# A change to a kernel

A Trainium2 kernel in raw Bass for eight cores. Each change is traced through the code before it is run; then its result is given, and at the end why.

## The kernel

This version passes the check below. Parts that the changes do not touch are left out, as marked.

~~~python
from contextlib import ExitStack
import numpy as np
import concourse.bass as bass
from concourse import mybir
ALU = mybir.AluOpType
ACT = mybir.ActivationFunctionType
AX_X = mybir.AxisListType.X
F32 = mybir.dt.float32
F32R = mybir.dt.float32r
BF16 = mybir.dt.bfloat16
I32 = mybir.dt.int32
CORES = 8
P = 128
HEADS = 16
EPS = 1e-5
BLOCK = 32
M_BITS = 3
EXPONENT = 0x7F800000
TINY = 2.0 ** -126
MAGIC = 1.5 * 2.0 ** (23 - M_BITS)
def at_least(eng, sem, value):
    if value > 0:
        eng.wait_ge(sem, value)
def xattn_ffn(nc, x, ctx_t, bias, wq, wk, wv, wp, proj_b, w_fc, b_fc, w_proj, b_proj, out, b_scratch):
    S, D = x.shape
    KEYS = ctx_t.shape[1]
    F = w_fc.shape[0]
    DC, FC = D // P, F // P
    HD = D // HEADS
    HG = P // HD
    G = HEADS // HG
    GK = HG * KEYS
    HH = HEADS // 2
    SC = HEADS * KEYS
    HK = HH * KEYS
    NPT = -(-HK // P)
    PR = -(-HK // NPT)
    STARTS = [min(c * PR, HK - PR) for c in range(NPT)]
    PIECES = [[c for c in range(NPT) if (STARTS[c] + PR > GK) == bool(part)] for part in range(2)]
    VD = HD + 1
    GV = HG * VD
    FIRST_HEAD = [STARTS[c] // KEYS for c in range(NPT)]
    HEADS_IN = [(STARTS[c] + PR - 1) // KEYS - FIRST_HEAD[c] + 1 for c in range(NPT)]
    HV = max(HEADS_IN)
    TILES = S // P
    QT = 4
    NB, XB = F // BLOCK, D // BLOCK
    B_FC, B_PROJ, B_OUT, BS = 0, F // D, F // D + 1, F // D + 2
    BR = BS * D // P
    WCH = F // D
    WCHUNKS = 2 * (F // (WCH * P))
    assert TILES == 2 * QT and G == 4 and WCH == 4 and HG * HD == P and WCHUNKS == 8
    stack = ExitStack()
    with stack:
        def sb(name, shape, dt):
            return stack.enter_context(nc.sbuf_tensor(name, shape, dt))
        def sem(name):
            return stack.enter_context(nc.semaphore(name))
        def by_block(ap, n):
            return ap.rearrange("p (n k) -> p n k", n=n)
        def spread(ap, n, k):
            return ap.unsqueeze(2).to_broadcast([P, n, k])
# ... lines 63 to 66 left out
        wp_hi = sb("wp_hi", [P, DC, D], F32R)
# ... lines 68 to 96 left out
        rz = sb("rz", [P, HEADS], F32)
        eps = sb("eps", [P, 2], F32)
        neg_half = sb("neg_half", [P, 2], F32)
        neg_one = sb("neg_one", [P, 1], F32)
        table_probe = sb("table_probe", [P, 1], F32)
        hid = sb("hid", [P, 2, F], F32)
        hq = sb("hq", [P, 2, F], BF16)
        st2 = sb("st2", [P, TILES, 6], F32)
        mv2 = sb("mv2", [P, TILES, 2], F32)
        ve2 = sb("ve2", [P, TILES], F32)
        rs2 = sb("rs2", [P, TILES], F32)
        nm2 = sb("nm2", [P, TILES], F32)
        nmr2 = sb("nmr2", [P, TILES], F32)
        xam = sb("xam", [P, 2, XB], F32)
        xex = sb("xex", [P, 2, XB], I32)
        xmag = sb("xmag", [P, 2, XB], F32)
        ham = sb("ham", [P, NB], F32)
        hexp = ham[:].bitcast(I32)
        hmag = sb("hmag", [P, 2, NB], F32)
        raw_fc = wfc_t[:].rearrange("p f a b -> p (f a b)").bitcast(F32).rearrange("p (r d) -> p r d", r=2 * DC)
        raw_pj = wpj_t[:].rearrange("p a b -> p (a b)").bitcast(F32).rearrange("p (r d) -> p r d", r=2 * DC)
        wk_raw, wv_raw = raw_fc[:, 0:DC, :], raw_fc[:, DC:, :]
        wq_raw, wp_raw = raw_pj[:, 0:DC, :], raw_pj[:, DC:, :]
# ... lines 120 to 124 left out
        xn2 = xn[:, 0:2, :]
# ... lines 126 to 128 left out
        psum = stack.enter_context(nc.psum_tensor("psum", [P, 8 * 512], F32))
        banks = psum[:].rearrange("p (b n) -> p b n", b=8)
        bank = [banks[:, b, :] for b in range(8)]
        TP_BANKS, AV_BANK, TO_BANK, PJ_BANK = (5, 4), 6, 4, 5
        K_BANK, V_BANK = 4, 6
        T1_BANKS = (0, 1, 2, 3, 4, 5, 6, 7)
        U_PAIRS, AM_BANK = ((0, 1), (2, 3), (6, 7)), 5
        D_BANKS, T4_BANKS = (4,) * (TILES - 2) + (2, 4), (3, 0)
        T3_BANKS = (0, 0) + (4,) * (TILES - 2)
        ham_late = bank[AM_BANK][:, 0:NB]
        xam_late = bank[AM_BANK][:, NB:NB + XB]
        av = banks[:, AV_BANK:AV_BANK + 2, 0:2 * GV].rearrange("p b (h v) -> p b h v", v=VD)
        ident_zero, ident_ready, zeroed = sem("ident_zero"), sem("ident_ready"), sem("zeroed")
        x_loaded = [sem(f"x_loaded{t}") for t in range(TILES)]
        wq_loaded = [sem(f"wq_loaded{i}") for i in range(2)]
        wk_loaded, wv_loaded, wp_loaded = sem("wk_loaded"), sem("wv_loaded"), sem("wp_loaded")
        ctx_loaded, b_loaded = sem("ctx_loaded"), sem("b_loaded")
        b_hi_ready, b_rest_ready, b_mid_ready = sem("b_hi_ready"), sem("b_rest_ready"), sem("b_mid_ready")
        ones_ready, pick_zeroed = sem("ones_ready"), sem("pick_zeroed")
# ... lines 148 to 151 left out
        wp_hi_ready, wp_lo_ready = sem("wp_hi_ready"), sem("wp_lo_ready")
        k_done, keys_hi_ready, keys_lo_ready = sem("k_done"), sem("keys_hi_ready"), sem("keys_lo_ready")
        v_done, v_rows_ready = sem("v_done"), sem("v_rows_ready")
        ln1_stats, ln1_moments, ln1_ve, ln1_rstd = sem("ln1_stats"), sem("ln1_moments"), sem("ln1_ve"), sem("ln1_rstd")
        xn_ready, t1_done, xn_hi_ready, xn_lo_ready = sem("xn_ready"), sem("t1_done"), sem("xn_hi_ready"), sem("xn_lo_ready")
# ... lines 157 to 163 left out
        wchunk_amax, wchunk_exp, wchunk_mag = sem("wchunk_amax"), sem("wchunk_exp"), sem("wchunk_mag")
        wchunk_sum, wchunk_q = sem("wchunk_sum"), sem("wchunk_q")
        wchunk_out = [[sem(f"wchunk_out{i}_{hf}") for hf in range(2)] for i in range(2)]
        ln2_stats, ln2_moments, ln2_ve, ln2_rstd = sem("ln2_stats"), sem("ln2_moments"), sem("ln2_ve"), sem("ln2_rstd")
        ln2_scales = sem("ln2_scales")
        xn2_ready, x_amax, x_exp, x_mag = sem("xn2_ready"), sem("x_amax"), sem("x_exp"), sem("x_mag")
        x_sum_pool = sem("x_sum_pool")
        x_sum, xq_ready, t3_done, xq_t_ready = sem("x_sum"), sem("xq_ready"), sem("t3_done"), sem("xq_t_ready")
        u_done, gelu_ready = sem("u_done"), sem("gelu_ready")
        h_amax, h_exp, h_mag, h_sum = sem("h_amax"), sem("h_exp"), sem("h_mag"), sem("h_sum")
# ... lines 174 to 176 left out
        Q_AT = {0: (0, 1), 1: (2, 3)}
        WQ_AT = {0: 2, 1: 3, 2: 4, 3: 5, 4: 6, 5: 7}
        NORM_AT = {3: 0, 4: 1, 5: 2, 6: 3}
        PREP_AT = {4: 0, 5: 1, 6: 2, 7: 3}
        T3_AT = {5: 0, 6: 1}
        WARM_UP = (48, 44, 20)
        DVE_X, AM_FIRST = 3, 2
        def u_pair(t, hf):
            first = U_PAIRS[(2 * t + hf) % 3][0]
            return banks[:, first:first + 2, :].rearrange("p b n -> p (b n)")
        def u_bank(t, k):
            return bank[U_PAIRS[(2 * t + k // 2) % 3][k % 2]]
# ... lines 189 to 198 left out
        def _(sp):
            def load_x(t):
                sp.dma_start(x_all[:, t, :], x[t * P:(t + 1) * P, :]).then_inc(x_loaded[t], 16)
            def load_weight(dst, src, loaded):
                sp.dma_start(dst, src.rearrange("(r p) d -> p r d", p=P)).then_inc(loaded, 16)
            def load_b(src, first, n):
                rows = slice(first * (D // P), (first + n) * (D // P))
                sp.dma_start(b_raw[rows], src.rearrange("(r n) -> r n", n=P)).then_inc(b_loaded, 16)
            def place_b():
                sp.wait_ge(b_lo_ready, 1)
                sp.dma_start(b_scratch.rearrange("t (r n) -> r t n", n=P), b_terms).then_inc(b_stored, 16)
                sp.wait_ge(b_stored, 16)
                sp.wait_ge(zeroed, 8)
                slots = [(k, 0, B_FC + k) for k in range(F // D)] + [(0, 1, B_PROJ), (1, 1, B_OUT)]
                for i, side, k in slots:
                    sp.dma_start(b_rows[i * HD:i * HD + 3, side, :], b_scratch[:, k * D:(k + 1) * D]).then_inc(b_rows_ready, 16)
            def load_bias(t):
                at_least(sp, biased, 2 * (t - 1))
                sp.dma_start(bias_in[:, t % 2, :], bias[t * P:(t + 1) * P, :]).then_inc(bias_loaded[t % 2], 16)
            def load_chunk(c, hf):
                at_least(sp, wchunk_q, 2 * (c - 2) + hf + 1)
                half = slice(hf * (F // 2), (hf + 1) * (F // 2))
                if c < WCHUNKS // 2:
                    first = (c * WCH + hf * (WCH // 2)) * P
                    src = w_fc[first:first + F // D // 2 * P, :].rearrange("(r p) d -> p r d", p=P)
                    dst = hid[:, c % 2, half].rearrange("p (r d) -> p r d", r=WCH // 2)
                else:
                    r = c - WCHUNKS // 2
                    src, dst = w_proj[r * P:(r + 1) * P, half], hid[:, c % 2, half]
                sp.dma_start(dst, src).then_inc(wchunk_loaded[c % 2][hf], 16)
            def transpose_chunk(c, hf):
                sp.wait_ge(wchunk_q, 2 * c + hf + 1)
                if c < WCHUNKS // 2:
                    sp.wait_ge(v_done, 1)
                    first = c * WCH + hf * (WCH // 2)
                    dst = wfc_t[:, first:first + WCH // 2].rearrange("p r k m -> p (r k) m")
                else:
                    sp.wait_ge(wp_lo_ready, 1)
                    r = c - WCHUNKS // 2
                    dst = wpj_t[:, hf * (FC // 2):(hf + 1) * (FC // 2), r * P:(r + 1) * P]
                sp.dma_start_transpose(dst, hq[:, c % 2, hf * (F // 2):(hf + 1) * (F // 2)]
                                       ).then_inc(wchunk_out[c % 2][hf], 16)
            def place_values():
                sp.wait_ge(v_rows_ready, 1)
                sp.wait_ge(zeroed, 7)
                for c, r, k, n, h, slot in runs[0::2]:
                    sp.dma_start(vals[r:r + n, c, slot], v_rows[k:k + n, h]).then_inc(vals_placed, 16)
# ... lines 246 to 249 left out
            for i in range(2):
                part = slice(i * (D // 2), (i + 1) * (D // 2))
                load_weight(wq_raw[:, :, part], wq[:, part], wq_loaded[i])
            load_weight(wv_raw, wv, wv_loaded)
            load_b(b_fc, B_FC, F // D)
            load_b(proj_b, B_PROJ, 1)
            load_b(b_proj, B_OUT, 1)
            for t in range(QT, TILES):
                load_x(t)
            load_bias(0)
            load_chunk(0, 0)
            load_chunk(0, 1)
            load_bias(1)
# ... lines 263 to 274 left out
            def transpose_hidden(t):
                at_least(sp, d_done, t - 1)
                for hf in range(2):
                    sp.wait_ge(hq_ready, 4 * t + 2 * hf + 2)
                    sp.dma_start_transpose(hq_t[:, t % 2, hf * (FC // 2):(hf + 1) * (FC // 2), :],
                                           hq[:, t % 2, hf * (F // 2):(hf + 1) * (F // 2)]
                                           ).then_inc(hq_t_landed[t % 2][hf], 16)
            def store(t):
                sp.wait_ge(y_ready, t + 1)
                sp.dma_start(out[t * P:(t + 1) * P, :], x_all[:, t, :]).then_inc(y_stored, 16)
# ... lines 285 to 293 left out
        def _(pool):
# ... lines 295 to 303 left out
            def rstd1(pair):
                tiles = slice(pair * 2, (pair + 1) * 2)
                pool.wait_ge(ln1_moments, (pair + 1) * 2)
                nc.gpsimd.tensor_tensor(ve1[:, tiles], mv1[:, tiles, 1], eps[:], ALU.add).then_inc(ln1_ve, 1)
                pool.wait_ge(ln1_ve, pair + 1)
                nc.gpsimd.tensor_tensor(rs1[:, tiles], ve1[:, tiles], neg_half[:], ALU.pow).then_inc(ln1_rstd, 1)
            def place_values():
                pool.wait_ge(v_rows_ready, 1)
                for c, r, k, n, h, slot in runs[1::2]:
                    nc.gpsimd.dma_start(vals[r:r + n, c, slot], v_rows[k:k + n, h]).then_inc(vals_placed_pool, 16)
            def quantize_weights(c):
                pool.wait_ge(wchunk_mag, c + 1)
                for hf in range(2):
                    half = slice(hf * (F // 2), (hf + 1) * (F // 2))
                    w = by_block(hid[:, c % 2, half], NB // 2)
                    magic = spread(hmag[:, c % 2, hf * (NB // 2):(hf + 1) * (NB // 2)], NB // 2, BLOCK)
                    nc.gpsimd.tensor_tensor(w, w, magic, ALU.add).then_inc(wchunk_sum, 1)
                    at_least(pool, wchunk_out[c % 2][hf], 16 * (c // 2))
                    pool.wait_ge(wchunk_sum, 2 * c + hf + 1)
                    nc.gpsimd.tensor_tensor(by_block(hq[:, c % 2, half], NB // 2), w, magic,
                                            ALU.subtract).then_inc(wchunk_q, 1)
            def split_b():
                pool.wait_ge(b_loaded, 3 * 16)
                nc.gpsimd.tensor_copy(b_terms[:, 0, :], b_raw).then_inc(b_hi_ready, 1)
                pool.wait_ge(b_hi_ready, 1)
                nc.gpsimd.tensor_tensor(b_rest, b_raw, b_terms[:, 0, :], ALU.subtract).then_inc(b_rest_ready, 1)
                pool.wait_ge(b_rest_ready, 1)
                nc.gpsimd.tensor_copy(b_terms[:, 1, :], b_rest).then_inc(b_mid_ready, 1)
                pool.wait_ge(b_mid_ready, 1)
                nc.gpsimd.tensor_tensor(b_terms[:, 2, :], b_rest, b_terms[:, 1, :], ALU.subtract).then_inc(b_lo_ready, 1)
            def rstd2(t):
                col = slice(t, t + 1)
                pool.wait_ge(ln2_moments, t + 1)
                nc.gpsimd.tensor_tensor(ve2[:, col], mv2[:, t, 1:2], eps[:, 0:1], ALU.add).then_inc(ln2_ve, 1)
                nc.gpsimd.tensor_tensor(nm2[:, col], mv2[:, t, 0:1], neg_one[:], ALU.mult)
                pool.wait_ge(ln2_ve, t + 1)
                nc.gpsimd.tensor_tensor(rs2[:, col], ve2[:, col], neg_half[:, 0:1], ALU.pow).then_inc(ln2_rstd, 1)
                pool.wait_ge(ln2_rstd, t + 1)
                nc.gpsimd.tensor_tensor(nmr2[:, col], nm2[:, col], rs2[:, col], ALU.mult).then_inc(ln2_scales, 1)
            def quantize_x(t):
                if t < DVE_X:
                    pool.wait_ge(x_sum, t + 1)
                else:
                    rows = by_block(xn2[:, t % 2, :], XB)
                    pool.wait_ge(x_mag, t + 1)
                    nc.gpsimd.tensor_tensor(rows, rows, spread(xmag[:, t % 2, :], XB, BLOCK), ALU.add).then_inc(x_sum_pool, 1)
                    pool.wait_ge(x_sum_pool, t - DVE_X + 1)
                at_least(pool, t3_done, t - 1)
                nc.gpsimd.tensor_tensor(by_block(xq[:, t % 2, :], XB), by_block(xn2[:, t % 2, :], XB),
                                        spread(xmag[:, t % 2, :], XB, BLOCK), ALU.subtract).then_inc(xq_ready, 1)
            nc.gpsimd.memset(keys_hi[:].bitcast(F32), 0.0).then_inc(zeroed, 1)
            nc.gpsimd.memset(keys_lo[:].bitcast(F32), 0.0).then_inc(zeroed, 1)
# ... lines 356 to 359 left out
            nc.gpsimd.memset(b_rows[:], 0.0).then_inc(zeroed, 1)
            nc.gpsimd.memset(ones[:], 1.0).then_inc(ones_ready, 1)
            nc.gpsimd.memset(pick[:], 0.0).then_inc(pick_zeroed, 1)
            pool.wait_ge(pick_zeroed, 1)
            for side in range(2):
                nc.gpsimd.memset(pick[side * HD:side * HD + 3, side, :], 1.0).then_inc(ones_ready, 1)
            split_b()
            rstd1(2)
            rstd1(3)
            place_values()
            quantize_weights(0)
            pool.wait_ge(wp_hi_ready, 1)
            nc.gpsimd.tensor_tensor(wp_lo[:], wp_raw, wp_hi[:].bitcast(F32), ALU.subtract).then_inc(wp_lo_ready, 1)
            quantize_weights(1)
            for t in range(TILES):
                if t >= 2:
                    rstd2(t - 2)
                if t in PREP_AT:
                    quantize_x(PREP_AT[t])
                if t in WQ_AT:
                    quantize_weights(WQ_AT[t])
            def quantize_hidden(t, hf):
                if t >= 2:
                    pool.wait_ge(hq_t_landed[t % 2][hf], 16 * (t // 2))
                else:
                    pool.wait_ge(wchunk_out[t][hf], 16 * (WCHUNKS // 2))
                for k in (2 * hf, 2 * hf + 1):
                    pool.wait_ge(h_sum, 4 * t + k + 1)
                    part = slice(k * D, (k + 1) * D)
                    nc.gpsimd.tensor_tensor(by_block(hq[:, t % 2, part], XB), by_block(hid_slot[t % 3][:, part], XB),
                                            spread(hmag[:, t % 2, k * XB:(k + 1) * XB], XB, BLOCK),
                                            ALU.subtract).then_inc(hq_ready, 1)
            quantize_hidden(0, 0)
            for t in range(1, TILES):
                quantize_hidden(t - 1, 1)
                if t <= 2:
                    rstd2(TILES - 3 + t)
                if 2 <= t < TILES - 2:
                    quantize_x(t + 2)
                quantize_hidden(t, 0)
            quantize_hidden(TILES - 1, 1)
        @block.scalar
        def _(act):
            def evacuate_xn(t):
                act.wait_ge(t1_done, t + 1)
                at_least(act, q_done, t // QT * G)
                cols = slice(t % QT * P, (t % QT + 1) * P)
                nc.scalar.copy(xn_hi[:, :, cols], bank[T1_BANKS[t]].rearrange("p (c n) -> p c n", c=DC)
                               ).then_inc(xn_hi_ready, 1)
            def evacuate_q(half, g, b):
                act.wait_ge(q_done, half * G + g + 1)
                nc.scalar.copy(q_hi[:, half, g, :], bank[b]).then_inc(q_hi_ready, 1)
            def exponentials(t, first, groups):
                for g in range(first, first + groups):
                    act.wait_ge(max_ready, 2 * t + g // 2 + 1)
                    for h in range(g * HG, (g + 1) * HG):
                        part = prob[:, t % 2, h * KEYS:(h + 1) * KEYS]
                        last = nc.scalar.activation(part, part, ACT.Exp, bias=nmx[:, t % 2, h:h + 1])
                    last.then_inc(exp_ready, 1)
            def evacuate_probs(t, g):
                if g == 0:
                    at_least(act, av_done, 2 * t)
                act.wait_ge(t2_done, G * t + g + 1)
                pieces = PIECES[g % 2]
                nc.scalar.copy(prob_t[0:PR, g // 2, pieces[0]:pieces[-1] + 1, :].rearrange("p c n -> p (c n)"),
                               bank[TP_BANKS[g % 2]][0:PR, 0:len(pieces) * P]).then_inc(prob_t_ready, 1)
            def evacuate_o(t):
                act.wait_ge(to_done, t + 1)
                at_least(act, pj_done, t)
                nc.scalar.copy(o_hi[:].rearrange("p a b -> p (a b)"), bank[TO_BANK]).then_inc(o_hi_ready, 1)
            def normalize2(t):
                act.wait_ge(ln2_scales, t + 1)
                at_least(act, xq_ready, t - 1)
                nc.scalar.activation(xn2[:, t % 2, :], x_all[:, t, :], ACT.Identity, bias=nmr2[:, t:t + 1],
                                     scale=rs2[:, t:t + 1]).then_inc(xn2_ready, 1)
            def evacuate_xq(t):
                act.wait_ge(t3_done, t + 1)
                at_least(act, u_done, 4 * (t - 1))
                nc.scalar.copy(xq_t[:, t % 2].rearrange("p a b -> p (a b)"),
                               bank[T3_BANKS[t]].bitcast(BF16)[:, 0:D]).then_inc(xq_t_ready, 1)
            def gelu(t, k):
                act.wait_ge(u_done, 4 * t + k + 1)
                nc.scalar.activation(u_bank(t, k), u_bank(t, k), ACT.Gelu).then_inc(gelu_ready, 1)
            def evacuate_hq(t, hf):
                act.wait_ge(t4_done, hf + 1)
                at_least(act, d_done, t - 1)
                nc.scalar.copy(hq_t[:, t % 2, hf * (FC // 2):(hf + 1) * (FC // 2), :].rearrange("p a b -> p (a b)"),
                               bank[T4_BANKS[hf]].bitcast(BF16)).then_inc(hq_t_ready, 1)
            def upper_wq(i):
                part = slice(i * (D // 2), (i + 1) * (D // 2))
                act.wait_ge(wq_loaded[i], 16)
                nc.scalar.copy(wq_hi[:, :, part], wq_raw[:, :, part]).then_inc(wq_hi_ready, 1)
            act.wait_ge(zeroed, 1)
            nc.scalar.copy(table_probe[:], eps[:, 0:1])
            for t in range(QT):
                evacuate_xn(t)
            upper_wq(0)
            upper_wq(1)
            act.wait_ge(k_done, 1)
            act.wait_ge(zeroed, 4)
            for h in range(HG):
                rows = slice(h * HD, (h + 1) * HD)
# ... lines 462 to 465 left out
            evacuate_q(0, 1, 1)
            act.wait_ge(zeroed, 6)
            act.wait_ge(v_done, 1)
            nc.scalar.copy(v_rows[0:KEYS, :, :, 0:HD], bank[V_BANK][0:KEYS, :].rearrange("k (f h d) -> k h f d", f=2, h=HH)
                           ).then_inc(v_rows_ready, 1)
# ... lines 471 to 473 left out
            evacuate_q(0, 3, 3)
            for t in range(QT, TILES):
                evacuate_xn(t)
            act.wait_ge(wp_loaded, 16)
            nc.scalar.copy(wp_hi[:], wp_raw).then_inc(wp_hi_ready, 1)
            for t in range(TILES):
                last, more = t == TILES - 1, t + 1 < TILES
                evacuate_probs(t, 0)
# ... lines 482 to 495 left out
                if more:
                    exponentials(t + 1, 0, 2)
                if t == 0:
                    exponentials(t + 1, 2, 1)
                for g in Q_AT.get(t, ()):
                    evacuate_q(1, g, g % 2)
                if t == 0:
# ... lines 503 to 527 left out
        def _(dve):
            def moments1(pair):
                tiles = (2 * pair, 2 * pair + 1)
                for t in tiles:
                    dve.wait_ge(x_loaded[t], 16)
                    nc.vector.bn_stats(st1[:, t, :], x_all[:, t, :]).then_inc(ln1_stats, 1)
                for t in tiles:
                    dve.wait_ge(ln1_stats, t + 1)
                    nc.vector.bn_aggr(mv1[:, t, :], st1[:, t, :]).then_inc(ln1_moments, 1)
            def normalize1(t):
                dve.wait_ge(ln1_rstd, t // 2 + 1)
                at_least(dve, t1_done, t - QT + 1)
                nc.vector.tensor_scalar(xn[:, t % QT, :], x_all[:, t, :], mv1[:, t, 0:1], rs1[:, t:t + 1],
                                        ALU.subtract, ALU.mult).then_inc(xn_ready, 1)
            def lower_xn(t):
                cols = slice(t % QT * P, (t % QT + 1) * P)
                dve.wait_ge(xn_hi_ready, t + 1)
                nc.vector.tensor_tensor(xn_lo[:, :, cols], bank[T1_BANKS[t]].rearrange("p (c n) -> p c n", c=DC),
                                        xn_hi[:, :, cols].bitcast(F32), ALU.subtract).then_inc(xn_lo_ready, 1)
            def lower_wq(i):
                part = slice(i * (D // 2), (i + 1) * (D // 2))
                dve.wait_ge(wq_hi_ready, i + 1)
                nc.vector.tensor_tensor(wq_lo[:, :, part], wq_raw[:, :, part], wq_hi[:, :, part].bitcast(F32),
                                        ALU.subtract).then_inc(wq_lo_ready, 1)
            def lower_q(half, g, b):
                dve.wait_ge(q_hi_ready, half * G + g + 1)
                nc.vector.tensor_tensor(q_lo[half][:, g], bank[b].rearrange("p (t n) -> p t n", n=P),
                                        q_hi[:, half, g, :].bitcast(F32).rearrange("p (t n) -> p t n", n=P),
                                        ALU.subtract).then_inc(q_lo_ready, 1)
            def bias_added(t, hf):
                cols = slice(hf * HH * KEYS, (hf + 1) * HH * KEYS)
                dve.wait_ge(bias_loaded[t % 2], 16 * (t // 2 + 1))
                dve.wait_ge(s_done, 2 * t + hf + 1)
                at_least(dve, t2_done, G * (t - 1))
                nc.vector.tensor_tensor(prob[:, t % 2, cols].rearrange("p (g n) -> p g n", g=2),
                                        banks[:, 2 * hf:2 * hf + 2, 0:GK],
                                        bias_in[:, t % 2, cols].rearrange("p (g n) -> p g n", g=2),
                                        ALU.add).then_inc(biased, 1)
            def maxima(t, hf):
                cols = slice(hf * HH * KEYS, (hf + 1) * HH * KEYS)
                dve.wait_ge(biased, 2 * t + hf + 1)
                nc.vector.tensor_reduce(nmx[:, t % 2, hf * HH:(hf + 1) * HH],
                                        prob[:, t % 2, cols].rearrange("p (h k) -> p h k", h=HH),
                                        AX_X, ALU.max, negate=True).then_inc(max_ready, 1)
            def normalize_o(t):
                dve.wait_ge(av_done, 2 * t + 2)
                sums = rz[:].rearrange("p (b h) -> p b h", b=2)
                nc.vector.reciprocal(sums, av[:, :, :, HD]).then_inc(rz_ready, 1)
                dve.wait_ge(rz_ready, t + 1)
                at_least(dve, to_done, t)
                if t == 0:
                    dve.wait_ge(b_stored, 16)
                nc.vector.tensor_tensor(o_rows[:].rearrange("p (b h d) -> p b h d", b=2, h=HH), av[:, :, :, 0:HD],
                                        sums.unsqueeze(3).to_broadcast([P, 2, HH, HD]), ALU.mult).then_inc(o_ready, 1)
            def lower_o(t):
                dve.wait_ge(o_hi_ready, t + 1)
                nc.vector.tensor_tensor(o_lo[:].rearrange("p a b -> p (a b)"), bank[TO_BANK],
                                        o_hi[:].rearrange("p a b -> p (a b)").bitcast(F32),
                                        ALU.subtract).then_inc(o_lo_ready, 1)
            def residual(t):
                dve.wait_ge(pj_done, t + 1)
                nc.vector.tensor_tensor(x_all[:, t, :], bank[PJ_BANK], x_all[:, t, :], ALU.add).then_inc(x2_ready, 1)
            def weight_maxima(c, hf):
                half = slice(hf * (F // 2), (hf + 1) * (F // 2))
                dve.wait_ge(wchunk_loaded[c % 2][hf], 16 * (c // 2 + 1))
                nc.vector.tensor_reduce(ham[:, hf * (NB // 2):(hf + 1) * (NB // 2)], by_block(hid[:, c % 2, half], NB // 2),
                                        AX_X, ALU.max, apply_absolute_value=True).then_inc(wchunk_amax, 1)
            def scale_weights(c):
                dve.wait_ge(wchunk_amax, 2 * c + 2)
                nc.vector.tensor_scalar(hexp, ham[:].bitcast(I32), EXPONENT, None,
                                        ALU.bitwise_and).then_inc(wchunk_exp, 1)
                dve.wait_ge(wchunk_exp, c + 1)
                at_least(dve, wchunk_q, 2 * (c - 1))
                nc.vector.tensor_scalar(hmag[:, c % 2, :], ham[:], TINY, MAGIC,
                                        ALU.max, ALU.mult).then_inc(wchunk_mag, 1)
            def stats2(t):
                dve.wait_ge(x2_ready, t + 1)
                nc.vector.bn_stats(st2[:, t, :], x_all[:, t, :]).then_inc(ln2_stats, 1)
            def moments2(t):
                dve.wait_ge(ln2_stats, t + 1)
                nc.vector.bn_aggr(mv2[:, t, :], st2[:, t, :]).then_inc(ln2_moments, 1)
            def x_maxima(t):
                return xam[:, t % 2, :] if t < AM_FIRST + 2 else xam_late
            def maxima_x(t):
                dve.wait_ge(xn2_ready, t + 1)
                nc.vector.tensor_reduce(x_maxima(t), by_block(xn2[:, t % 2, :], XB), AX_X, ALU.max,
                                        apply_absolute_value=True).then_inc(x_amax, 1)
            def exponents_x(t):
                dve.wait_ge(x_amax, t + 1)
                bits = x_maxima(t).bitcast(I32)
                nc.vector.tensor_scalar(bits, bits, EXPONENT, None, ALU.bitwise_and).then_inc(x_exp, 1)
            def constants_x(t):
                dve.wait_ge(x_exp, t + 1)
                nc.vector.tensor_scalar(xmag[:, t % 2, :], x_maxima(t), TINY, MAGIC, ALU.max,
                                        ALU.mult).then_inc(x_mag, 1)
            def sums_x(t):
                dve.wait_ge(x_mag, t + 1)
                rows = by_block(xn2[:, t % 2, :], XB)
                nc.vector.tensor_tensor(rows, rows, spread(xmag[:, t % 2, :], XB, BLOCK), ALU.add).then_inc(x_sum, 1)
            def h_maxima(t, hf):
                half = slice(hf * (NB // 2), (hf + 1) * (NB // 2))
                return ham[:, half] if t < AM_FIRST else ham_late[:, half]
            def maxima_h(t, hf):
                dve.wait_ge(gelu_ready, 4 * t + 2 * hf + 2)
                nc.vector.tensor_reduce(h_maxima(t, hf), by_block(u_pair(t, hf), NB // 2), AX_X, ALU.max,
                                        apply_absolute_value=True).then_inc(h_amax, 1)
            def exponents_h(t, hf):
                dve.wait_ge(h_amax, 2 * t + hf + 1)
                bits = h_maxima(t, hf).bitcast(I32)
                nc.vector.tensor_scalar(bits, bits, EXPONENT, None, ALU.bitwise_and).then_inc(h_exp, 1)
            def constants_h(t, hf):
                dve.wait_ge(h_exp, 2 * t + hf + 1)
                if t < 2:
                    dve.wait_ge(wchunk_q, 2 * (WCHUNKS - 1 + t))
                at_least(dve, hq_ready, 4 * (t - 2) + 2 * hf + 2)
                nc.vector.tensor_scalar(hmag[:, t % 2, hf * (NB // 2):(hf + 1) * (NB // 2)], h_maxima(t, hf), TINY, MAGIC,
                                        ALU.max, ALU.mult).then_inc(h_mag, 1)
            def sums_h(t, k):
                dve.wait_ge(h_mag, 2 * t + k // 2 + 1)
                at_least(dve, hq_ready, 4 * (t - 2))
                nc.vector.tensor_tensor(by_block(hid_slot[t % 3][:, k * D:(k + 1) * D], XB), by_block(u_bank(t, k), XB),
                                        spread(hmag[:, t % 2, k * XB:(k + 1) * XB], XB, BLOCK), ALU.add).then_inc(h_sum, 1)
            def result(t):
                dve.wait_ge(d_done, t + 1)
                nc.vector.tensor_tensor(x_all[:, t, :], bank[D_BANKS[t]], x_all[:, t, :], ALU.add).then_inc(y_ready, 1)
            for pair in range(QT // 2):
                moments1(pair)
                normalize1(2 * pair)
                normalize1(2 * pair + 1)
            for t in range(QT):
                lower_xn(t)
            lower_wq(0)
            lower_wq(1)
            dve.wait_ge(zeroed, 5)
            for h in range(HG):
                rows, cols = slice(h * HD, (h + 1) * HD), slice(h * KEYS, (h + 1) * KEYS)
                dve.wait_ge(keys_hi_ready, h + 1)
                nc.vector.scalar_tensor_tensor(keys_lo[rows, :, cols],
                                               bank[K_BANK][rows, 0:GK].rearrange("p (g k) -> p g k", g=G),
                                               float(HD) ** -0.5, keys_hi[rows, :, cols].bitcast(F32),
                                               ALU.mult, ALU.subtract).then_inc(keys_lo_ready, 1)
            lower_q(0, 0, 0)
            lower_q(0, 1, 1)
            for pair in range(QT // 2, QT):
                moments1(pair)
            bias_added(0, 0)
            maxima(0, 0)
            for t in range(QT, TILES):
                normalize1(t)
            for hf in range(2):
                weight_maxima(0, hf)
            lower_q(0, 2, 2)
# ... lines 680 to 690 left out
            for t in range(TILES):
# ... lines 692 to 704 left out
                if t in PREP_AT:
                    s = PREP_AT[t]
                    maxima_x(s)
                    exponents_x(s)
                    constants_x(s)
                    if s < DVE_X:
                        sums_x(s)
                if last:
                    maxima_h(0, 0)
                    exponents_h(0, 0)
# ... lines 715 to 764 left out
        def _(pe):
            def transpose_xn(t):
                pe.wait_ge(xn_ready, t + 1)
                for c in range(DC):
                    last = nc.tensor.transpose(bank[T1_BANKS[t]][:, c * P:(c + 1) * P], xn[:, t % QT, c * P:(c + 1) * P], ident[:])
                last.then_inc(t1_done, 1)
# ... lines 771 to 785 left out
            def scores(t, hf):
                half, i = t // QT, t % QT
                rows = slice(i * P, (i + 1) * P)
                at_least(pe, biased, 2 * (t - 1) + hf + 1)
                pe.wait_ge(q_lo_ready, 2 * hf + 2 if t == 0 else G if t == 1 else G + 2 if t == 2 else 2 * G)
                for g in (2 * hf, 2 * hf + 1):
                    dst = bank[g][:, 0:GK]
                    nc.tensor.matmul(dst, q_hi[:, half, g, rows], keys_hi[:, g, :], start=True, stop=False)
                    nc.tensor.matmul(dst, q_hi[:, half, g, rows], keys_lo[:, g, :], start=False, stop=False)
                    last = nc.tensor.matmul(dst, q_lo[half][:, g, i], keys_hi[:, g, :], start=False, stop=True)
                last.then_inc(s_done, 1)
            def transpose_probs(t, g):
                pe.wait_ge(exp_ready, G * t + g + 1)
                if g == 0:
                    at_least(pe, x2_ready, t - 1)
                elif g == 1:
                    at_least(pe, o_lo_ready, t)
                else:
                    pe.wait_ge(prob_t_ready, G * t + g - 1)
                for i, c in enumerate(PIECES[g % 2]):
                    first = g // 2 * HK + STARTS[c]
                    last = nc.tensor.transpose(bank[TP_BANKS[g % 2]][0:PR, i * P:(i + 1) * P],
                                               prob[:, t % 2, first:first + PR], ident[:])
                last.then_inc(t2_done, 1)
            def products(t, g):
                if g == 0:
                    at_least(pe, o_ready, t)
                pe.wait_ge(prob_t_ready, G * t + g + 1)
                for c in PIECES[g % 2]:
                    heads = slice(FIRST_HEAD[c] * VD, (FIRST_HEAD[c] + HEADS_IN[c]) * VD)
                    last = nc.tensor.matmul(bank[AV_BANK + g // 2][:, heads], prob_t[0:PR, g // 2, c, :],
                                            vals[0:PR, c, 0:HEADS_IN[c], g // 2, :],
                                            start=c == 0, stop=c == NPT - 1, skip_group_check=True)
                if g % 2:
                    last.then_inc(av_done, 1)
            def transpose_o(t):
                pe.wait_ge(o_ready, t + 1)
                for g in range(G):
                    last = nc.tensor.transpose(bank[TO_BANK][:, g * P:(g + 1) * P], o_rows[:, g * P:(g + 1) * P], ident[:])
                last.then_inc(to_done, 1)
            def project_upper(t):
                pe.wait_ge(o_hi_ready, t + 1)
                at_least(pe, x2_ready, t)
                nc.tensor.matmul(bank[PJ_BANK], pick[:, 0, :], b_rows[:, 1, :], start=True, stop=False)
                for g in range(G):
                    nc.tensor.matmul(bank[PJ_BANK], o_hi[:, g, :], wp_hi[:, g, :], start=False, stop=False)
                    nc.tensor.matmul(bank[PJ_BANK], o_hi[:, g, :], wp_lo[:, g, :], start=False, stop=False)
            def project_lower(t):
                pe.wait_ge(o_lo_ready, t + 1)
                for g in range(G):
                    last = nc.tensor.matmul(bank[PJ_BANK], o_lo[:, g, :], wp_hi[:, g, :], start=False, stop=g == G - 1)
                last.then_inc(pj_done, 1)
            def transpose_xq(t):
                pe.wait_ge(xq_ready, t + 1)
                at_least(pe, xq_t_ready, t)
                at_least(pe, y_ready, t - 3)
                dst = bank[T3_BANKS[t]].bitcast(BF16)[:, 0:D]
                for c in range(DC):
                    last = nc.tensor.transpose(dst[:, c * P:(c + 1) * P], xq[:, t % 2, c * P:(c + 1) * P], ident_bf[:])
                last.then_inc(t3_done, 1)
            def start_hidden(t, halves):
                at_least(pe, h_sum, 4 * (t - 1) + 2 * max(halves))
                for k in range(2 * min(halves), 2 * max(halves) + 2):
                    rows = slice(k * HD, (k + 1) * HD)
                    nc.tensor.matmul(u_bank(t, k), ones[rows, :], b_rows[rows, 0, :], start=True, stop=False,
                                     tile_position=(k * HD, 0))
            def hidden(t, k):
                for c in range(DC):
                    last = nc.tensor.matmul(u_bank(t, k), xq_t[:, t % 2, c, :], wfc_t[:, k * WCH:(k + 1) * WCH, c, :],
                                            start=False, stop=c == DC - 1)
                last.then_inc(u_done, 1)
            def transpose_hq(t, hf):
                pe.wait_ge(hq_ready, 4 * t + 2 * hf + 2)
                for i in range(FC // 2):
                    m = hf * (FC // 2) + i
                    last = nc.tensor.transpose(bank[T4_BANKS[hf]].bitcast(BF16)[:, i * P:(i + 1) * P],
                                               hq[:, t % 2, m * P:(m + 1) * P], ident_bf[:])
                last.then_inc(t4_done, 1)
# ... lines 864 to 881 left out
            def keep_warm(n):
                for i in range(n):
                    nc.tensor.transpose(bank[V_BANK].bitcast(BF16)[:, 0:P], ident_bf[:], ident_bf[:])
# ... lines 885 to 916 left out
            scores(1, 0)
            pe.wait_ge(xn_lo_ready, QT + 2)
            transpose_probs(0, 0)
            transpose_probs(0, 1)
            scores(1, 1)
            for t in range(TILES):
# ... lines 923 to 928 left out
                if t == 0:
                    pe.wait_ge(vals_placed, 16 * len(runs[0::2]))
                    pe.wait_ge(vals_placed_pool, 16 * len(runs[1::2]))
                    pe.wait_ge(xn_lo_ready, TILES)
                elif t + 1 < TILES:
                    scores(t + 1, 1)
                    transpose_probs(t, 1)
                else:
                    pe.wait_ge(biased, 2 * TILES)
                    for i in range(2):
                        for hf in range(2):
                            pe.wait_ge(wchunk_out[i][hf], 16 * (WCHUNKS // 4))
                    pe.wait_ge(xq_t_ready, 2)
                    start_hidden(0, (0, 1))
                    hidden(0, 0)
                    transpose_probs(t, 0)
                    hidden(0, 1)
# ... lines 946 to 952 left out
                transpose_probs(t, 3)
                if t >= 1:
                    products(t, 1)
                products(t, 2)
                products(t, 3)
                if t + 1 < TILES:
                    pe.wait_ge(biased, 2 * (t + 2))
# ... lines 960 to 963 left out
                if t >= 1:
                    pe.wait_ge(wp_lo_ready, 1)
                    pe.wait_ge(b_rows_ready, 6 * 16)
                    pe.wait_ge(ones_ready, 3)
                    project_upper(t - 1)
                    project_lower(t - 1)
# ... lines 970 to 996 left out
def build_program(shapes):
    nc = bass.Bass("TRN2", target_bir_lowering=False)
    args = [nc.dram_tensor(name, shape, F32, kind="ExternalInput").ap() for name, shape in shapes]
    out = nc.dram_tensor("out", shapes[0][1], F32, kind="ExternalOutput").ap()
    (terms,), (hidden_terms,) = shapes[7][1], shapes[9][1]
    b_scratch = nc.dram_tensor("b_scratch", (3, hidden_terms + 2 * terms), BF16, kind="Internal").ap()
    xattn_ffn(nc, *args, out, b_scratch)
    return nc
# ... lines 1005 to 1010 left out
    rows = length // parts
# ... lines 1012 to 1017 left out
    for core in range(CORES):
# ... lines 1019 to 1026 left out
~~~

## The check

Each version is built for the chip and then run in the instruction-level simulator with its race detector on. The run must end, and the outputs must be finite and agree with the reference within bounds. A version can fail by a data race, a semaphore race, a deadlock, NaN or inf, wrong values, a read of memory that it has not written, or a refusal by the build. The simulator fills memory that was never written with NaN and refuses most reads of bytes that still belong to an earlier tile. The race detector takes semaphore waits and drains, with what follows from them, as order. Queue order serves between TensorE's matmuls and transposes, except in the row-tile case below; on another engine it does not order a compute instruction's write after an earlier compute instruction's read, whatever the distance. It also counts as data races, when nothing orders them, two engines on one PSUM bank and 32-partition quadrant, reads included; two matmuls from different row tiles of one tiling mode into one bank and quadrant; and two Pool instructions in which different Q7 cores both read or both write the same 16 partitions, the cores being counted from each operand's start partition. A wait on an engine's compute instruction covers its earlier compute instructions. Most reads of SBUF or PSUM bytes last written under another tensor's name are refused, padding included.

## Change 1, to the kernel above

~~~diff
--- before.py
+++ after.py
@@ -97,7 +97,7 @@
         rz = sb("rz", [P, HEADS], F32)
         eps = sb("eps", [P, 2], F32)
         neg_half = sb("neg_half", [P, 2], F32)
-        neg_one = sb("neg_one", [P, 1], F32)
+        neg_one = sb("neg_one", [P, 2], F32)
         table_probe = sb("table_probe", [P, 1], F32)
         hid = sb("hid", [P, 2, F], F32)
         hq = sb("hq", [P, 2, F], BF16)
@@ -107,11 +107,9 @@
         rs2 = sb("rs2", [P, TILES], F32)
         nm2 = sb("nm2", [P, TILES], F32)
         nmr2 = sb("nmr2", [P, TILES], F32)
-        xam = sb("xam", [P, 2, XB], F32)
-        xex = sb("xex", [P, 2, XB], I32)
+        xam = sb("xam", [P, XB], F32)
         xmag = sb("xmag", [P, 2, XB], F32)
         ham = sb("ham", [P, NB], F32)
-        hexp = ham[:].bitcast(I32)
         hmag = sb("hmag", [P, 2, NB], F32)
         raw_fc = wfc_t[:].rearrange("p f a b -> p (f a b)").bitcast(F32).rearrange("p (r d) -> p r d", r=2 * DC)
         raw_pj = wpj_t[:].rearrange("p a b -> p (a b)").bitcast(F32).rearrange("p (r d) -> p r d", r=2 * DC)
@@ -135,6 +133,9 @@
         U_PAIRS, AM_BANK = ((0, 1), (2, 3), (6, 7)), 5
         D_BANKS, T4_BANKS = (4,) * (TILES - 2) + (2, 4), (3, 0)
         T3_BANKS = (0, 0) + (4,) * (TILES - 2)
+        W_BANK, W_START_BANK = 3, 7
+        w_columns = slice(GK, GK + NB)
+        xam_early = bank[W_BANK][:, GK + NB:GK + NB + XB]
         ham_late = bank[AM_BANK][:, 0:NB]
         xam_late = bank[AM_BANK][:, NB:NB + XB]
         av = banks[:, AV_BANK:AV_BANK + 2, 0:2 * GV].rearrange("p b (h v) -> p b h v", v=VD)
@@ -167,7 +168,6 @@
         ln2_stats, ln2_moments, ln2_ve, ln2_rstd = sem("ln2_stats"), sem("ln2_moments"), sem("ln2_ve"), sem("ln2_rstd")
         ln2_scales = sem("ln2_scales")
         xn2_ready, x_amax, x_exp, x_mag = sem("xn2_ready"), sem("x_amax"), sem("x_exp"), sem("x_mag")
-        x_sum_pool = sem("x_sum_pool")
         x_sum, xq_ready, t3_done, xq_t_ready = sem("x_sum"), sem("xq_ready"), sem("t3_done"), sem("xq_t_ready")
         u_done, gelu_ready = sem("u_done"), sem("gelu_ready")
         h_amax, h_exp, h_mag, h_sum = sem("h_amax"), sem("h_exp"), sem("h_mag"), sem("h_sum")
@@ -180,7 +180,7 @@
         PREP_AT = {4: 0, 5: 1, 6: 2, 7: 3}
         T3_AT = {5: 0, 6: 1}
         WARM_UP = (48, 44, 20)
-        DVE_X, AM_FIRST = 3, 2
+        LAST_EARLY, AM_FIRST = 3, 2
         def u_pair(t, hf):
             first = U_PAIRS[(2 * t + hf) % 3][0]
             return banks[:, first:first + 2, :].rearrange("p b n -> p (b n)")
@@ -250,13 +250,13 @@
             for i in range(2):
                 part = slice(i * (D // 2), (i + 1) * (D // 2))
                 load_weight(wq_raw[:, :, part], wq[:, part], wq_loaded[i])
+            for t in range(QT, TILES):
+                load_x(t)
             load_weight(wv_raw, wv, wv_loaded)
+            load_bias(0)
             load_b(b_fc, B_FC, F // D)
             load_b(proj_b, B_PROJ, 1)
             load_b(b_proj, B_OUT, 1)
-            for t in range(QT, TILES):
-                load_x(t)
-            load_bias(0)
             load_chunk(0, 0)
             load_chunk(0, 1)
             load_bias(1)
@@ -331,23 +331,20 @@
                 nc.gpsimd.tensor_copy(b_terms[:, 1, :], b_rest).then_inc(b_mid_ready, 1)
                 pool.wait_ge(b_mid_ready, 1)
                 nc.gpsimd.tensor_tensor(b_terms[:, 2, :], b_rest, b_terms[:, 1, :], ALU.subtract).then_inc(b_lo_ready, 1)
-            def rstd2(t):
-                col = slice(t, t + 1)
-                pool.wait_ge(ln2_moments, t + 1)
-                nc.gpsimd.tensor_tensor(ve2[:, col], mv2[:, t, 1:2], eps[:, 0:1], ALU.add).then_inc(ln2_ve, 1)
-                nc.gpsimd.tensor_tensor(nm2[:, col], mv2[:, t, 0:1], neg_one[:], ALU.mult)
-                pool.wait_ge(ln2_ve, t + 1)
-                nc.gpsimd.tensor_tensor(rs2[:, col], ve2[:, col], neg_half[:, 0:1], ALU.pow).then_inc(ln2_rstd, 1)
-                pool.wait_ge(ln2_rstd, t + 1)
+            def rstd2(pair):
+                col = slice(2 * pair, 2 * pair + 2)
+                pool.wait_ge(ln2_moments, 2 * pair + 2)
+                nc.gpsimd.tensor_tensor(ve2[:, col], mv2[:, col, 1], eps[:], ALU.add).then_inc(ln2_ve, 1)
+                nc.gpsimd.tensor_tensor(nm2[:, col], mv2[:, col, 0], neg_one[:], ALU.mult)
+                pool.wait_ge(ln2_ve, pair + 1)
+                nc.gpsimd.tensor_tensor(rs2[:, col], ve2[:, col], neg_half[:], ALU.pow).then_inc(ln2_rstd, 1)
+                pool.wait_ge(ln2_rstd, pair + 1)
                 nc.gpsimd.tensor_tensor(nmr2[:, col], nm2[:, col], rs2[:, col], ALU.mult).then_inc(ln2_scales, 1)
             def quantize_x(t):
-                if t < DVE_X:
-                    pool.wait_ge(x_sum, t + 1)
-                else:
-                    rows = by_block(xn2[:, t % 2, :], XB)
-                    pool.wait_ge(x_mag, t + 1)
-                    nc.gpsimd.tensor_tensor(rows, rows, spread(xmag[:, t % 2, :], XB, BLOCK), ALU.add).then_inc(x_sum_pool, 1)
-                    pool.wait_ge(x_sum_pool, t - DVE_X + 1)
+                rows = by_block(xn2[:, t % 2, :], XB)
+                pool.wait_ge(x_mag, t + 1)
+                nc.gpsimd.tensor_tensor(rows, rows, spread(xmag[:, t % 2, :], XB, BLOCK), ALU.add).then_inc(x_sum, 1)
+                pool.wait_ge(x_sum, t + 1)
                 at_least(pool, t3_done, t - 1)
                 nc.gpsimd.tensor_tensor(by_block(xq[:, t % 2, :], XB), by_block(xn2[:, t % 2, :], XB),
                                         spread(xmag[:, t % 2, :], XB, BLOCK), ALU.subtract).then_inc(xq_ready, 1)
@@ -363,17 +360,18 @@
             pool.wait_ge(pick_zeroed, 1)
             for side in range(2):
                 nc.gpsimd.memset(pick[side * HD:side * HD + 3, side, :], 1.0).then_inc(ones_ready, 1)
-            split_b()
+            pool.wait_ge(ones_ready, 3)
             rstd1(2)
             rstd1(3)
+            split_b()
             place_values()
             quantize_weights(0)
             pool.wait_ge(wp_hi_ready, 1)
             nc.gpsimd.tensor_tensor(wp_lo[:], wp_raw, wp_hi[:].bitcast(F32), ALU.subtract).then_inc(wp_lo_ready, 1)
             quantize_weights(1)
             for t in range(TILES):
-                if t >= 2:
-                    rstd2(t - 2)
+                if t >= 3 and t % 2:
+                    rstd2((t - 3) // 2)
                 if t in PREP_AT:
                     quantize_x(PREP_AT[t])
                 if t in WQ_AT:
@@ -392,8 +390,8 @@
             quantize_hidden(0, 0)
             for t in range(1, TILES):
                 quantize_hidden(t - 1, 1)
-                if t <= 2:
-                    rstd2(TILES - 3 + t)
+                if t == 1:
+                    rstd2(TILES // 2 - 1)
                 if 2 <= t < TILES - 2:
                     quantize_x(t + 2)
                 quantize_hidden(t, 0)
@@ -428,7 +426,7 @@
                 at_least(act, pj_done, t)
                 nc.scalar.copy(o_hi[:].rearrange("p a b -> p (a b)"), bank[TO_BANK]).then_inc(o_hi_ready, 1)
             def normalize2(t):
-                act.wait_ge(ln2_scales, t + 1)
+                act.wait_ge(ln2_scales, t // 2 + 1)
                 at_least(act, xq_ready, t - 1)
                 nc.scalar.activation(xn2[:, t % 2, :], x_all[:, t, :], ACT.Identity, bias=nmr2[:, t:t + 1],
                                      scale=rs2[:, t:t + 1]).then_inc(xn2_ready, 1)
@@ -474,8 +472,6 @@
             evacuate_q(0, 3, 3)
             for t in range(QT, TILES):
                 evacuate_xn(t)
-            act.wait_ge(wp_loaded, 16)
-            nc.scalar.copy(wp_hi[:], wp_raw).then_inc(wp_hi_ready, 1)
             for t in range(TILES):
                 last, more = t == TILES - 1, t + 1 < TILES
                 evacuate_probs(t, 0)
@@ -496,6 +492,8 @@
                 if more:
                     exponentials(t + 1, 0, 2)
                 if t == 0:
+                    act.wait_ge(wp_loaded, 16)
+                    nc.scalar.copy(wp_hi[:], wp_raw).then_inc(wp_hi_ready, 1)
                     exponentials(t + 1, 2, 1)
                 for g in Q_AT.get(t, ()):
                     evacuate_q(1, g, g % 2)
@@ -587,18 +585,23 @@
             def residual(t):
                 dve.wait_ge(pj_done, t + 1)
                 nc.vector.tensor_tensor(x_all[:, t, :], bank[PJ_BANK], x_all[:, t, :], ALU.add).then_inc(x2_ready, 1)
+            def w_maxima(c):
+                return ham[:] if c == 0 else bank[W_START_BANK if c == 1 else W_BANK][:, w_columns]
             def weight_maxima(c, hf):
                 half = slice(hf * (F // 2), (hf + 1) * (F // 2))
                 dve.wait_ge(wchunk_loaded[c % 2][hf], 16 * (c // 2 + 1))
-                nc.vector.tensor_reduce(ham[:, hf * (NB // 2):(hf + 1) * (NB // 2)], by_block(hid[:, c % 2, half], NB // 2),
+                if c == 1:
+                    dve.wait_ge(xn_lo_ready, TILES)
+                nc.vector.tensor_reduce(w_maxima(c)[:, hf * (NB // 2):(hf + 1) * (NB // 2)],
+                                        by_block(hid[:, c % 2, half], NB // 2),
                                         AX_X, ALU.max, apply_absolute_value=True).then_inc(wchunk_amax, 1)
             def scale_weights(c):
                 dve.wait_ge(wchunk_amax, 2 * c + 2)
-                nc.vector.tensor_scalar(hexp, ham[:].bitcast(I32), EXPONENT, None,
-                                        ALU.bitwise_and).then_inc(wchunk_exp, 1)
+                bits = w_maxima(c).bitcast(I32)
+                nc.vector.tensor_scalar(bits, bits, EXPONENT, None, ALU.bitwise_and).then_inc(wchunk_exp, 1)
                 dve.wait_ge(wchunk_exp, c + 1)
                 at_least(dve, wchunk_q, 2 * (c - 1))
-                nc.vector.tensor_scalar(hmag[:, c % 2, :], ham[:], TINY, MAGIC,
+                nc.vector.tensor_scalar(hmag[:, c % 2, :], w_maxima(c), TINY, MAGIC,
                                         ALU.max, ALU.mult).then_inc(wchunk_mag, 1)
             def stats2(t):
                 dve.wait_ge(x2_ready, t + 1)
@@ -607,7 +610,7 @@
                 dve.wait_ge(ln2_stats, t + 1)
                 nc.vector.bn_aggr(mv2[:, t, :], st2[:, t, :]).then_inc(ln2_moments, 1)
             def x_maxima(t):
-                return xam[:, t % 2, :] if t < AM_FIRST + 2 else xam_late
+                return xam_early if t < LAST_EARLY else xam[:] if t == LAST_EARLY else xam_late
             def maxima_x(t):
                 dve.wait_ge(xn2_ready, t + 1)
                 nc.vector.tensor_reduce(x_maxima(t), by_block(xn2[:, t % 2, :], XB), AX_X, ALU.max,
@@ -620,10 +623,6 @@
                 dve.wait_ge(x_exp, t + 1)
                 nc.vector.tensor_scalar(xmag[:, t % 2, :], x_maxima(t), TINY, MAGIC, ALU.max,
                                         ALU.mult).then_inc(x_mag, 1)
-            def sums_x(t):
-                dve.wait_ge(x_mag, t + 1)
-                rows = by_block(xn2[:, t % 2, :], XB)
-                nc.vector.tensor_tensor(rows, rows, spread(xmag[:, t % 2, :], XB, BLOCK), ALU.add).then_inc(x_sum, 1)
             def h_maxima(t, hf):
                 half = slice(hf * (NB // 2), (hf + 1) * (NB // 2))
                 return ham[:, half] if t < AM_FIRST else ham_late[:, half]
@@ -657,7 +656,9 @@
             for t in range(QT):
                 lower_xn(t)
             lower_wq(0)
+            moments1(QT // 2)
             lower_wq(1)
+            moments1(QT // 2 + 1)
             dve.wait_ge(zeroed, 5)
             for h in range(HG):
                 rows, cols = slice(h * HD, (h + 1) * HD), slice(h * KEYS, (h + 1) * KEYS)
@@ -667,13 +668,11 @@
                                                float(HD) ** -0.5, keys_hi[rows, :, cols].bitcast(F32),
                                                ALU.mult, ALU.subtract).then_inc(keys_lo_ready, 1)
             lower_q(0, 0, 0)
+            for t in range(QT, TILES):
+                normalize1(t)
             lower_q(0, 1, 1)
-            for pair in range(QT // 2, QT):
-                moments1(pair)
             bias_added(0, 0)
             maxima(0, 0)
-            for t in range(QT, TILES):
-                normalize1(t)
             for hf in range(2):
                 weight_maxima(0, hf)
             lower_q(0, 2, 2)
@@ -707,8 +706,6 @@
                     maxima_x(s)
                     exponents_x(s)
                     constants_x(s)
-                    if s < DVE_X:
-                        sums_x(s)
                 if last:
                     maxima_h(0, 0)
                     exponents_h(0, 0)
@@ -931,6 +928,10 @@
                     pe.wait_ge(vals_placed_pool, 16 * len(runs[1::2]))
                     pe.wait_ge(xn_lo_ready, TILES)
                 elif t + 1 < TILES:
+                    if t - 1 in WQ_AT:
+                        pe.wait_ge(wchunk_mag, WQ_AT[t - 1] + 1)
+                    if t - 1 in PREP_AT:
+                        pe.wait_ge(x_mag, PREP_AT[t - 1] + 1)
                     scores(t + 1, 1)
                     transpose_probs(t, 1)
                 else:
@@ -939,6 +940,7 @@
                         for hf in range(2):
                             pe.wait_ge(wchunk_out[i][hf], 16 * (WCHUNKS // 4))
                     pe.wait_ge(xq_t_ready, 2)
+                    pe.wait_ge(x_mag, LAST_EARLY)
                     start_hidden(0, (0, 1))
                     hidden(0, 0)
                     transpose_probs(t, 0)
@@ -953,6 +955,8 @@
                 transpose_probs(t, 3)
                 if t >= 1:
                     products(t, 1)
+                if t == 0:
+                    pe.wait_ge(wchunk_mag, 2)
                 products(t, 2)
                 products(t, 3)
                 if t + 1 < TILES:
~~~

### Trace

1. The hunks in order.
- `neg_one` becomes [P,2].
- `xam` is halved, and `xex` and `hexp` go.
- New PSUM views: `w_columns` (GK to GK+NB) in banks 3 and 7, and `xam_early` in bank 3 behind them.
- `x_sum_pool` goes, and `DVE_X` becomes `LAST_EARLY` = 3.
- SP loads x tiles 4 to 7 before wv, and bias 0 before the b vectors.
- `rstd2` works on pairs, and `quantize_x` does every sum on Pool.
- Pool waits `ones_ready` 3, and `split_b` moves behind `rstd1`.
- `normalize2` waits `t // 2 + 1`.
- ACT's `wp_hi` copy moves into trip 0.
- DVE: weight and x maxima move to PSUM, `sums_x` goes, `moments1` and `normalize1` move earlier.
- PE gains waits on `wchunk_mag` and `x_mag`.

2. Sizes. One bank holds `bank[PJ_BANK]` of D columns, and HG*HD = 128 with G = 4 gives D = 512 and HD = 32. WCH = 4 gives F = 2048, so NB = 64 and XB = 16. `xam_early` therefore ends at GK+80. Scores use `bank[g][:, 0:GK]`. `av` uses 2*GV = 2*4*33 = 264 columns of banks 6 and 7. KEYS is not printed. The piece arithmetic with overlapping `STARTS` suits a KEYS such as 77 (GK = 308, end 388), which fits and misses `av`. SBUF shrinks, apart from 4 bytes for `neg_one`.

3. Are the new operands legal? DVE writes fp32 and int32 to PSUM, both 4-byte types, and each instruction has at most one PSUM tensor input. `ham_late` and `xam_late` already take the same three operations in PSUM. The Trainium skill's PSUM page allows this, and says engine writes leave the has_written bits alone. Pool touches only SBUF here. `neg_one[:]` has its fill among the omitted lines, so its full coverage cannot be read.

4. Bank 7, chunk 1. `weight_maxima(1)` adds `dve.wait_ge(xn_lo_ready, TILES)`. The eighth `lower_xn` follows `xn_hi_ready` 8, hence ACT's read of bank 7 and PE's transpose of tile 7. So the earlier users are finished. The next user is `products(0, 2)`, which writes `bank[AV_BANK + 1]` = 7. PE now waits `wchunk_mag` 2 first, which covers the last read in `scale_weights(1)`. Products (0,0) and (0,1) and `keep_warm` write bank 6. Closed for the bank conflict.

5. Could that wait deadlock? `scale_weights(1)` needs `wchunk_amax` 4 and `wchunk_q` at 0, so Pool is not in the way. Chunk 1 loads with `at_least` on a negative value. PE has already issued transposes (0,0) to (0,3) by then and had waited `xn_lo_ready` 8. DVE must run `lower_xn` 4 to 7 before `weight_maxima(1)`; their call sites are left out, so this order is not readable.

6. Bank 3, chunks 2 to 7. At PE trip t from 1 to 6, before `scores(t + 1, 1)` into banks 2 and 3, PE waits `wchunk_mag` for `WQ_AT[t - 1] + 1`. At t=1 that is 3 (chunk 2), at t=3 it is 5 (chunk 4), at t=6 it is 8 (chunk 7). So scores never overtake the DVE reads of the preceding trip. In the other direction, DVE must have passed `bias_added(t + 1, 1)`, which waits `s_done`, before touching bank 3 in trip t. That call order is left out.

7. Does `weight_maxima(3)` overwrite columns that `scale_weights(2)` still reads? Queue order on DVE does not settle that. PE's wait on `wchunk_mag` 3 precedes `scores(2, 1)`, and `bias_added(2, 1)` waits on its `s_done`. So DVE receives an order after its own read, provided the bias precedes the chunk in the trip. The same chain serves later chunks.

8. `xam_early` for tiles 0, 1, 2 at DVE trips 4, 5, 6. PE trip 5 waits `x_mag` 1 before `scores(6, 1)`, and trip 6 waits `x_mag` 2 before `scores(7, 1)`. Trip 7 waits `x_mag` 3 before `start_hidden(0, (0, 1))`, which writes banks 0 to 3. Tile 3 uses `xam` alone, and tiles 4 and later use `xam_late`. Reuse and bank sharing both close through the step 7 chain. Bank 3's weight and x columns are disjoint.

9. `rstd2` pairs. Pool trips 3, 5, 7 run pairs 0, 1, 2, waiting `ln2_moments` 2, 4, 6. `ln2_scales` then reaches 1, 2, 3. `normalize2(0)` waits 1, `normalize2(3)` waits 2, and `normalize2(5)` waits 3. Tile 0 is first prepared in trip 4, after pair 0. Pair 3 runs in the hidden phase at t = 1 and waits for 8 moments, one trip sooner than tile 7 did. Tile 7's residual depends on `pj_done` 8, whose PE line is left out. Bank 5 is both `PJ_BANK` and `AM_BANK`, with late maxima from t = 2, so the last projection has to be early; no cycle is visible. `nm2` has no increment, but the later `ln2_rstd` wait covers it.

10. `quantize_x`. The sum waits `x_mag` t+1, the difference waits `x_sum` t+1, and every tile increments once: 1 at tile 0, 4 at tile 3, 8 at tile 7. `maxima_x` has finished reading `xn2` by `x_mag`. `constants_x(t)` rewrites `xmag[t % 2]` only after `xn2_ready`, which needed `xq_ready` t-1, i.e. tile t-2 done. Closed.

11. Pool start. The `pick` memset at partition 32 is run by core 0 counted from its start, and full-width `rstd1` follows, where core 2 writes there. That would be a race between cores. `pool.wait_ge(ones_ready, 3)` closes it: one memset of `ones` plus two of `pick`. Moving `split_b` later keeps its own waits, and `normalize_o(0)` still waits `b_stored`.

12. DVE order. `normalize1(4..7)` waits `ln1_rstd` 3 and 4. Pool gives those after `ln1_moments` 6 and 8, and both `moments1` calls now precede. Pool no longer waits for the b load before them. `xn_ready` 5 still covers the `keys_lo` reads of bank 4, which tile 4's transpose overwrites.

13. The `wp_hi` move. ACT reaches it after `exponentials(1, 0, 2)`, which waits `max_ready` 3, from `scores(1, 0)` issued before the loop. Pool blocks at `wp_hi_ready` only after `quantize_weights(0)`, so `wchunk_q` 2 for `scale_weights(2)` is available. PE needs `wp_lo_ready` only at trip 1. No cycle.

14. Weighing. No printed line yields a certain fault. The riskiest access is the DVE maxima in bank 3 beside scores; `pe.wait_ge(wchunk_mag, WQ_AT[t - 1] + 1)` closes its later side. The residual risk is a race or a deadlock in omitted call order. The forecast is a pass.

Verdict before the run: it passes the check (chance of passing: 75 in 100).

### Result

The version passed the check. It also gave the right result on a Trainium2 chip.

## Why change 1 passed

A near version failed with a data race:

~~~text
RaceCondition: Serialization hazard (Pool instruction with Q7 core 0 writing SBUF partitions 32-47 then Pool instruction with Q7 core 2 writing SBUF partitions 32-47): the earlier instruction is Pool instruction #24 and engine Pool is only synchronized with Pool instructions through #22 when the current instruction issues; two Q7 cores both reading, or both writing, the same 16 SBUF partitions at the same time can corrupt data and hang the Pool engine (seen on trn2 hardware). Make the Pool engine wait for the earlier instruction's completion before it issues the current one.
Earlier instruction:
[cut]
~~~

From that version to this one:

~~~diff
--- before.py
+++ after.py
@@ -361,4 +361,5 @@
             for side in range(2):
                 nc.gpsimd.memset(pick[side * HD:side * HD + 3, side, :], 1.0).then_inc(ones_ready, 1)
+            pool.wait_ge(ones_ready, 3)
             rstd1(2)
             rstd1(3)
@@ -590,4 +591,6 @@
                 half = slice(hf * (F // 2), (hf + 1) * (F // 2))
                 dve.wait_ge(wchunk_loaded[c % 2][hf], 16 * (c // 2 + 1))
+                if c == 1:
+                    dve.wait_ge(xn_lo_ready, TILES)
                 nc.vector.tensor_reduce(w_maxima(c)[:, hf * (NB // 2):(hf + 1) * (NB // 2)],
                                         by_block(hid[:, c % 2, half], NB // 2),
~~~

The place that the near version breaks is the start of the Pool stream. The second memset of 1.0 into `pick`, `pick[side * HD:side * HD + 3, side, :]` with `side` = 1 and HD = 32, starts at partition 32. In a Pool compute instruction the Q7 cores are counted from the operand's start, so core 0 writes partitions 32 to 34. `split_b()`, which used to follow, now stands after `rstd1(3)`, so `rstd1(2)` comes next; its full-width `ve1` add has core 2 write partitions 32-47. Its only wait, `ln1_moments`, is on DVE work and does not order the `pick` memsets.

`pool.wait_ge(ones_ready, 3)` closes this: one memset of `ones` and two of `pick` make the count 3, so all three have completed.

The near version lacks that line, and its message reports core 0 then core 2 writing partitions 32-47, with Pool synchronized only through #22 when #24 matters. The message excerpt does not name the operands, but the code leaves one pair. Between `pool.wait_ge(pick_zeroed, 1)` and the next wait on Pool's own work, `ln1_ve`, only the `side` = 1 memset starts at partition 32, and only the first `rstd1(2)` add, over all 128 partitions, has core 2 write partitions 32-47. The rule comes from the message; the GPSIMD page of the Trainium skill agrees that consecutive Pool instructions are no barrier between cores.

The near version also lacks `dve.wait_ge(xn_lo_ready, TILES)`. No printed run shows what its absence alone does (not run).

The trace in hindsight. Step 11 decided it: it named the memset at partition 32, cores 0 and 2, and the count of 3 that closes the hazard. Its numbers hold on recount.

One detail is wrong: step 5 says that chunk 1 loads with `at_least` on a negative value, but `2 * (c - 2) + hf + 1` is -1 for the first half and 0 for the second; neither waits, so its conclusion stands. Steps 3, 5, 6, 7 and 9 leaned on left-out lines: the fill of `neg_one`, the call sites of `lower_xn` 4 to 7, the order of bias and chunk inside a DVE trip, and PE's last projection. Step 2 guessed KEYS as 77.

The pass settles those doubts for the simulator: no deadlock, no race in banks 3 and 7, no unwritten `neg_one`. The chip run separately gave the right result. Step 14 ranked the bank 3 maxima as riskiest, whereas the printed failure was in the Pool start.

To carry over. When a block is moved away from behind a Pool memset that starts at a nonzero partition, check whether a Pool instruction that now follows writes the same 16 partitions from another Q7 core, and whether a Pool wait on the memset or on a later Pool compute instruction, or a Pool drain, stands between them.
